# A change to a kernel

A Trainium2 kernel in raw Bass. Each change is traced through the code before it is run; then its result is given, and at the end why.

## The inputs

From the reference program:

~~~python
kernel_name = 'mk_macaron_d1_jaxref_r8_382a0a'
~~~

The reference program's inputs, by name, type and shape:

~~~text
L0_attn_x: float32 [1, 1024, 256]
L0_attn_Wq: float32 [256, 256]
L0_attn_Wk: float32 [256, 64]
L0_attn_Wv: float32 [256, 64]
L0_attn_Wo: float32 [256, 256]
L0_attn_bo: float32 [256]
L0_ffn_router_weight: float32 [8, 256]
L0_ffn_e_score_correction_bias: float32 [8]
L0_ffn_gate_w: float32 [8, 176, 256]
L0_ffn_up_w: float32 [8, 176, 256]
L0_ffn_down_w: float32 [8, 256, 176]
L0_ffn_shared_gate_w: float32 [352, 256]
L0_ffn_shared_up_w: float32 [352, 256]
L0_ffn_shared_down_w: float32 [256, 352]
~~~

## The kernel

This version passes the check below. Parts that the changes do not touch are left out, as marked.

~~~python
from contextlib import ExitStack
import concourse.bass as bass
from concourse import mybir
F32 = mybir.dt.float32
F32R = mybir.dt.float32r
BF16 = mybir.dt.bfloat16
I32 = mybir.dt.int32
ALU = mybir.AluOpType
ACT = mybir.ActivationFunctionType
AX_X = mybir.AxisListType.X
P = 128
T = 1024
TT = T // P
H = 256
HC = H // P
E = 8
NG = 4
I_MOE = 176
I_SHARED = 352
SH_BLOCKS = -(-I_SHARED // P)
RT_BLOCKS = E * I_MOE // P
BLOCKS = SH_BLOCKS + RT_BLOCKS
HALF = 512
STEPS = 2 * BLOCKS
WARM = 18
LAST = BLOCKS - 2
GU = 4 * P
WB = GU + H
SCALE = 2.5
EPS = 1e-5
HEADS = 16
KV = 4
QG = HEADS // KV
D = 16
UNITS = TT * KV
QK_SCALE = 0.25
NEG = -1e30
GR = 2 * D
C_WQ = 0
C_WK = C_WQ + HC * QG * P
C_WV = C_WK + HC * P
C_WO = C_WV + HC * KV * D
C_RW = C_WO + QG * H
C_END = C_RW + HC * E
def macaron_kernel(nc, x_in, w_blocks, w_small, row_kind, router_bias, out_bias, out):
    with ExitStack() as ctx:
        def sb(name, shape, dt=F32, stack=ctx):
            return stack.enter_context(nc.sbuf_tensor(name, shape, dt))
        def sem(name):
            return ctx.enter_context(nc.semaphore(name))
        psum = ctx.enter_context(nc.psum_tensor("psum", [P, 8, 512], F32))
        bank = [psum[:, i, :] for i in range(8)]
        x = sb("x", [P, TT, H])
        xh = sb("xh", [P, HC, T], F32R)
        xl = sb("xl", [P, HC, T], F32R)
# ... lines 56 to 61 left out
        ident = sb("ident", [P, P])
# ... lines 63 to 71 left out
        mv = sb("mv", [P, TT, 2])
        ve = sb("ve", [P, TT])
        lnv = sb("lnv", [P, TT])
        rs = sb("rs", [P, TT])
# ... lines 76 to 83 left out
            cwb = sb("cwb", [P, RT_BLOCKS + 1, T], F32, ffn_stack)
# ... lines 85 to 108 left out
            rexp = sb("rexp", [P, QG, KV, GR], F32, attn_stack)
            rden = sb("rden", [P, QG * P], F32, attn_stack)
            att = sb("att", [P, QG * P], F32, attn_stack)
            oh = sb("oh", [P, QG * P], F32R, attn_stack)
            ol = sb("ol", [P, QG * P], F32R, attn_stack)
        wsm = cwb[:, RT_BLOCKS - 2:RT_BLOCKS + 1, :].rearrange("p a b -> p (a b)")
        xn = act_h[:, :, :].rearrange("p a (b n) -> p (a b) n", n=H)
        cw_dram = nc.dram_tensor("cw_dram", (TT * E, P), F32, kind="Internal").ap()
        s_x = [sem(f"s_x{k}") for k in range(2)]
# ... lines 118 to 128 left out
        s_ve = sem("s_ve")
        s_ln = sem("s_ln")
        s_rs = sem("s_rs")
        s_xn = sem("s_xn")
        s_xt = sem("s_xt")
        s_xh = sem("s_xh")
        s_xl = sem("s_xl")
# ... lines 136 to 143 left out
        s_ones = sem("s_ones")
# ... lines 145 to 177 left out
        s_pal = [sem(f"s_pal{k}") for k in range(2)]
# ... lines 179 to 183 left out
        s_vr = [sem(f"s_vr{k}") for k in range(2)]
# ... lines 185 to 188 left out
        s_rden = sem("s_rden")
        s_att = sem("s_att")
        s_oh = sem("s_oh")
        s_ol = sem("s_ol")
        s_wo = sem("s_wo")
        s_x2 = sem("s_x2")
        s_out = sem("s_out")
        PAIRS = TT // 2
        block = ctx.enter_context(nc.Block())
        def small_part(k):
            return slice(k * C_RW // 3, (k + 1) * C_RW // 3)
        def block_cols(b, a, z):
# ... lines 201 to 215 left out
        N_CWB = [sum(len(expert_runs(b)) for b in range(RT_BLOCKS) if stage_of(b) == k) for k in range(3)]
# ... lines 217 to 287 left out
        def _(pool):
# ... lines 289 to 307 left out
            def low_gate_up(b, r, n):
                pool.wait_ge(s_guh, n)
                pool.tensor_tensor(wl[:, r, 0:GU], block_cols(b, 0, GU), wh[:, r, 0:GU].bitcast(F32),
                                   ALU.subtract).then_inc(s_gul, 1)
            def low_down(b, r, n):
                pool.wait_ge(s_dwh, n)
                pool.tensor_tensor(wl[:, r, GU:WB], block_cols(b, GU, WB), wh[:, r, GU:WB].bitcast(F32),
                                   ALU.subtract).then_inc(s_dwl, 1)
            def first_low_parts(f):
                for b in range(2):
                    low_gate_up(b, b, BLOCKS * f + b + 1)
                    low_down(b, b, BLOCKS * f + b + 1)
            def low_parts(f):
                n = BLOCKS * f + 1
                low_gate_up(2, 0, n + 2)
                with pool.Fori(1, LAST // 2) as j:
                    for k in range(2):
                        low_gate_up(2 * j + k + 1, 1 - k, n + 2 * j + k + 1)
                        low_down(2 * j + k, k, n + 2 * j + k)
                low_gate_up(LAST + 1, 1, n + LAST + 1)
                low_down(LAST, 0, n + LAST)
                low_down(LAST + 1, 1, n + LAST + 1)
# ... lines 330 to 356 left out
            def own_tile(j, k, first=False):
                u, s = 8 * j + k, k % 2
                if not (first and k < 2):
                    pool.wait_ge(s_av, u - 1)
                for w, there in ((0, s_pah[1]), (1, s_pal[1])):
                    pool.wait_ge(there, u + 1)
                    pool.tensor_tensor(idle_p[:, 2 * s + w:2 * s + w + 1], kinds[:, 0:1], kinds[:, 1:2], ALU.add)
                    pool.affine_select(out=pcur[:, s, w, :].rearrange("p (h q) -> p h q", h=QG),
                                       in_=pall[:, s, w, :].rearrange("p (h q) -> p h q", h=QG),
                                       compare_op=ALU.is_ge, fill=0.0, base=0,
                                       pattern=[[0, QG], [1, P]], channel_multiplier=-1).then_inc(s_pm, 1)
            def heads_low(i):
                pool.wait_ge(s_oh, i + 1)
                if not (isinstance(i, int) and i == 0):
                    pool.wait_ge(s_wo, i)
                pool.tensor_tensor(ol[:], att[:], oh[:].bitcast(F32), ALU.subtract).then_inc(s_ol, 1)
            def unit_pair(j, first=False):
                for k in range(8):
                    own_tile(j, k, first)
                    if k == 5:
                        heads_low(2 * j)
                    if k == 1 and not first:
                        heads_low(2 * j - 1)
            unit_pair(0, True)
            with pool.Fori(1, TT // 2) as j:
                unit_pair(j)
            heads_low(TT - 1)
            first_low_parts(1)
            low_parts(1)
        @block.scalar
        def _(act):
            def inv_std(p, h):
                ts = slice(h * TT // 2, (h + 1) * TT // 2)
                act.wait_ge(s_ve, 2 * p + h + 1)
                act.activation(lnv[:, ts], ve[:, ts], ACT.Ln).then_inc(s_ln, 1)
                act.wait_ge(s_ln, 4 * p + 2 * h + 1)
                act.activation(rs[:, ts], lnv[:, ts], ACT.Exp, scale=-0.5).then_inc(s_ln, 1)
            def highs(p, h):
                for b in (2 * h, 2 * h + 1):
                    act.wait_ge(s_xt, PAIRS * p + b + 1)
                    act.activation(xh[:, :, 2 * P * b:2 * P * (b + 1)],
                                   bank[b].rearrange("p (c n) -> p c n", c=HC), ACT.Copy).then_inc(s_xh, 1)
            def high_gate_up(b, r, last):
                if last is not None:
                    act.wait_ge(s_u, last + 1)
                act.activation(wh[:, r, 0:GU], block_cols(b, 0, GU), ACT.Copy).then_inc(s_guh, 1)
            def high_down(b, r, last):
                if last is not None:
                    act.wait_ge(s_down, last + 1)
                act.activation(wh[:, r, GU:WB], block_cols(b, GU, WB), ACT.Copy).then_inc(s_dwh, 1)
            def half_step(f, j, k, first=False, last=False):
                s = STEPS * f + 4 * j + k
                act.wait_ge(s_g, s + 1)
                if not first:
                    act.wait_ge(s_hl, s - 3)
                act.activation(act_h[:, k, :], bank[4 + 2 * (k % 2)], ACT.Silu).then_inc(s_silu, 1)
                if first:
                    if k == 3:
                        high_gate_up(2, 0, s - 1)
                elif last:
                    if k == 0:
                        high_gate_up(LAST + 1, 1, s - 1)
                elif k % 2 == 0:
                    high_gate_up(2 * j + k // 2 + 1, (k // 2 + 1) % 2, s - 1)
                if last and k == 3 and f == 0:
                    act.preload_act_table_set("natural_log_exp_and_others")
                act.wait_ge(s_h, s + 1)
                if not first:
                    act.wait_ge(s_down, s - 3)
                act.activation(hh[:, k, :], act_h[:, k, :], ACT.Copy).then_inc(s_hh, 1)
                if last:
                    if k < 2:
                        high_down(LAST + k, k, s - 2)
                elif k % 2 == 0 and not first:
                    high_down(2 * j + k // 2, k // 2, s - 2)
            def first_blocks(f, b):
                if f == 0:
                    act.wait_ge(s_w[b], 16)
                high_gate_up(b, b, STEPS * f - 2 + b if f else None)
                high_down(b, b, STEPS * f - 2 + b if f else None)
            def ffn(f):
                def split_small(k):
                    if f == 0:
                        act.activation(ah[:, small_part(k)], wsm[:, small_part(k)], ACT.Copy).then_inc(s_ah, 1)
                half_step(f, 0, 0, first=True)
                if f == 0:
                    act.wait_ge(s_small, 16)
                split_small(0)
                half_step(f, 0, 1, first=True)
                split_small(1)
                act.wait_ge(s_logit, f + 1)
                act.activation(r8[:, 0, :], r8[:, 1, :], ACT.Exp, scale=-1.0).then_inc(s_er, 1)
                half_step(f, 0, 2, first=True)
                split_small(2)
                if f == 0:
                    act.wait_ge(s_w[2], 16 * 4)
                half_step(f, 0, 3, first=True)
                half_step(f, 1, 0)
                act.wait_ge(s_cwt, f + 1)
                act.activation(cwt[:], bank[7][0:TT * E, 0:P], ACT.Copy).then_inc(s_cwc, 1)
                for k in range(1, 4):
                    half_step(f, 1, k)
                with act.Fori(2, LAST // 2) as j:
                    for k in range(4):
                        half_step(f, j, k)
                for k in range(4):
                    half_step(f, LAST // 2, k, last=True)
            act.preload_act_table_set("natural_log_exp_and_others")
            for h in range(2):
                inv_std(0, h)
                first_blocks(0, h)
                highs(0, h)
            act.wait_ge(s_router, 16)
            act.activation(rw[:, :, 0, :], wsm[:, C_RW:C_END].rearrange("p (c e) -> p c e", c=HC), ACT.Copy).then_inc(s_rh, 1)
            ffn(0)
            inv_std(1, 0)
            for h in range(2):
                a, z = h * TT // 2, (h + 1) * TT // 2
                if h == 0:
                    highs(1, 0)
                    inv_std(1, 1)
                act.wait_ge(s_kp, h + 1)
                act.activation(kh[:, HALF * h:HALF * (h + 1)], bank[4], ACT.Copy).then_inc(s_kh, 1)
                for g in range(QG):
                    n = QG * h + g
                    act.wait_ge(s_qp, n + 1)
                    if n >= 2:
                        act.wait_ge(s_qs, n - 1)
                    act.activation(qh[:, n % 2, :], bank[5 + g % 2], ACT.Copy, scale=QK_SCALE).then_inc(s_qh, 1)
                    if g % 2 == 0:
                        act.activation(qb[:, 0, :], bank[5], ACT.Copy, scale=kinds[:, 0:1]).then_inc(s_qb, 1)
                    if n == 1:
                        highs(1, 1)
                    if g == 1:
                        act.wait_ge(s_v, h + 1)
                        act.activation(vc[:, a + 1:z + 1, :, 0:D], vf[:, a + 1:z + 1, :, :], ACT.Copy).then_inc(s_vch, 1)
                    if g == 2:
                        act.wait_ge(s_vd, h + 1)
                        act.activation(vdc[:, a:z, :, 0:D], vd[:, a:z], ACT.Copy).then_inc(s_vch, 1)
            for b in range(2):
                first_blocks(1, b)
            def unit(j, k, first=False):
                u = 8 * j + k
                s = k % 2
                if not (first and k == 0):
                    probs_high(u - 1, 1 - s, first and k < 3)
                if not (first and k < 2):
                    act.wait_ge(s_pt[1], u - 1)
                if k % 4 == 0 and not first:
                    act.wait_ge(s_rexp, 2 * j + k // 4 - 1)
                for h in range(QG):
                    lo = (h % 2) * 2 * P
                    if h % 2 == 0:
                        act.wait_ge(s_nm, 2 * u + h // 2 + 1)
                    i = act.activation(prob[:, s, h * P:(h + 1) * P], bank[2 * s + h // 2][:, lo:lo + P],
                                       ACT.Exp, bias=nmax[:, s, h:h + 1], accum_out=psums[:, k // 4, k % 4, h:h + 1])
                    if h % 2:
                        i.then_inc(s_exp[h // 2], 1)
                if k in (1, 5) and not (first and k == 1):
                    inverse_sums(2 * j + (-1 if k == 1 else 0))
                if k in (2, 6) and not (first and k == 2):
                    heads_high(2 * j + (-1 if k == 2 else 0))
            def probs_high(u, s, first):
                for b in range(2):
                    act.wait_ge(s_pt[b], u + 1)
                    if not first and b == 0:
                        act.wait_ge(s_av, u - 1)
                    act.activation(pall[:, s, 0, 2 * P * b:2 * P * (b + 1)], bank[4 + 3 * b][:, 0:2 * P], ACT.Copy)\
                       .then_inc(s_pah[b], 1)
            def inverse_sums(i):
                act.wait_ge(s_rt, i + 1)
                if not (isinstance(i, int) and i == 0):
                    act.wait_ge(s_att, i)
                act.activation(rden[:], bank[5], ACT.Copy).then_inc(s_rden, 1)
            def heads_high(i):
                act.wait_ge(s_att, i + 1)
                if not (isinstance(i, int) and i == 0):
                    act.wait_ge(s_wo, i)
                act.activation(oh[:], att[:], ACT.Copy).then_inc(s_oh, 1)
            for k in range(8):
                unit(0, k, True)
            with act.Fori(1, TT // 2) as j:
                for k in range(8):
                    unit(j, k)
            probs_high(UNITS - 1, 1, False)
            inverse_sums(TT - 1)
            heads_high(TT - 1)
            for h in range(2):
                inv_std(2, h)
                highs(2, h)
            ffn(1)
        @block.tensor
        def _(pe):
            def prep(p, h):
                if p == 0:
                    pe.wait_ge(s_pool, 6)
                for b in (2 * h, 2 * h + 1):
                    pe.wait_ge(s_xn, PAIRS * p + b + 1)
                    for c in range(HC):
                        for t in range(2):
                            at = (2 * c + t) * P
                            i = pe.transpose(bank[b][:, at:at + P], xn[:, 2 * b + t, c * P:(c + 1) * P], ident[:])
                    i.then_inc(s_xt, 1)
            def product(dst, left, right, n_left=None, first=True):
                pairs = [(0, 0), (0, 1), (1, 0)]
                chunks = len(left[0])
                for c in range(chunks):
                    for n, (a, b) in enumerate(pairs):
                        i = pe.matmul(dst, left[a][c], right[b][c], start=first and c == 0 and n == 0,
                                      stop=c == chunks - 1 and n == 2, skip_group_check=not first)
                return i
            def cols(w, at, n):
                return [w[:, at + c * n:at + (c + 1) * n] for c in range(HC)]
            def gate_up(f, j, k, t, r, first=False):
                s = STEPS * f + 4 * j + k
                if first:
                    pe.wait_ge(s_xl, PAIRS * 2 * f + 2 * t + 2)
                pe.wait_ge(s_gul, BLOCKS * f + 2 * j + r + 1)
                if not (first and k < 2):
                    pe.wait_ge(s_h, s - 1)
                for n, sm in ((0, s_g), (1, s_u)):
                    left = [[w[:, r, (2 * n + c) * P:(2 * n + c + 1) * P] for c in range(HC)] for w in (wh, wl)]
                    right = [[v[:, c, HALF * t:HALF * (t + 1)] for c in range(HC)] for v in (xh, xl)]
                    product(bank[4 + 2 * (k % 2) + n], left, right).then_inc(sm, 1)
# ... lines 581 to 598 left out
                                      rw[:, c, :, :].rearrange("p a e -> p (a e)"), start=n == 0, stop=n == 2 * HC - 1)
                i.then_inc(s_lp, 1)
            def ffn(f):
                gate_up(f, 0, 0, 0, 0, True)
                prep(2 * f, 1)
                gate_up(f, 0, 1, 0, 1, True)
                if f == 0:
                    pe.wait_ge(s_rl, 1)
                pe.wait_ge(s_xl, PAIRS * (2 * f + 1))
                logits()
                open_sums((0, 1))
                down(f, 0, 0, 0, 0)
                gate_up(f, 0, 2, 1, 0, True)
                down(f, 0, 1, 0, 1)
                gate_up(f, 0, 3, 1, 1, True)
                pe.wait_ge(s_logit, f + 1)
                open_sums((2, 3))
                gate_up(f, 1, 0, 0, 0)
                down(f, 0, 2, 1, 0)
                pe.wait_ge(s_h, STEPS * f + 4)
                pe.wait_ge(s_cw, f + 1)
                pe.transpose(bank[7][0:TT * E, 0:P], r8[:, 6, :], ident[:]).then_inc(s_cwt, 1)
                pe.wait_ge(s_cwc, f + 1)
                gate_up(f, 1, 1, 1, 0)
                down(f, 0, 3, 1, 1)
                def rest_of_pair(j):
                    gate_up(f, j, 2, 0, 1)
                    down(f, j, 0, 0, 0)
                    gate_up(f, j, 3, 1, 1)
                    down(f, j, 1, 1, 0)
                with pe.Fori(1, LAST // 2 - 1) as j:
                    rest_of_pair(j)
                    gate_up(f, j + 1, 0, 0, 0)
                    down(f, j, 2, 0, 1)
                    gate_up(f, j + 1, 1, 1, 0)
                    down(f, j, 3, 1, 1)
                z = LAST // 2
                rest_of_pair(z - 1)
                gate_up(f, z, 0, 0, 0)
                down(f, z - 1, 2, 0, 1)
                gate_up(f, z, 1, 0, 1)
                down(f, z - 1, 3, 1, 1)
                gate_up(f, z, 2, 1, 0)
                down(f, z, 0, 0, 0)
                down(f, z, 1, 0, 1)
                gate_up(f, z, 3, 1, 1)
                down(f, z, 2, 1, 0)
                down(f, z, 3, 1, 1)
# ... lines 647 to 649 left out
            for n in range(WARM):
                pe.matmul(bank[7], zeros[:, 0:P], zeros[:], start=True, stop=True)
            prep(0, 0)
            ffn(0)
            prep(1, 0)
            for h in range(2):
                pe.wait_ge(s_xl, PAIRS + 2 * h + 2)
                if h:
                    pe.wait_ge(s_kl, h)
                product(bank[4], parts(C_WK, P), xs(HALF * h, HALF * (h + 1))).then_inc(s_kp, 1)
                if h:
                    pe.wait_ge(s_v, h)
# ... lines 662 to 691 left out
            def turn(u, s, first=False):
                for b in range(2):
                    pe.wait_ge(s_exp[b], u + 1)
                    if not first:
                        pe.wait_ge(s_pal[b], u)
                    for h in range(2):
                        at = (2 * b + h) * P
                        i = pe.transpose(bank[4 + 3 * b][:, h * P:(h + 1) * P], prob[:, s, at:at + P], ident[:])
                    i.then_inc(s_pt[b], 1)
            def values(j, g, s, r, first=False):
                i = 2 * j + r
                pe.wait_ge(s_pal[1], 4 * i + g + 1)
                if g == 0:
                    pe.wait_ge(s_vr[r], 32 * (j + 1))
                    if not first:
                        pe.wait_ge(s_att, i)
                cs = slice(g * P, (g + 1) * P)
                for w in range(2):
                    o = g == 0 and w == 0
                    pe.matmul(bank[6], vprev[:, r, cs], pall[:, s, w, :], start=o, stop=False, skip_group_check=True)
                for w in range(2):
                    pe.wait_ge(s_pm, 8 * i + 2 * g + w + 1)
                    m = pe.matmul(bank[6], vdiff[:, r, cs], pcur[:, s, w, :], start=False, stop=g == KV - 1 and w == 1, skip_group_check=True)
                m.then_inc(s_av, 1)
            def turn_sums(i):
                pe.wait_ge(s_rexp, i + 1)
                if not (isinstance(i, int) and i == 0):
                    pe.wait_ge(s_x2, i)
                for h in range(QG):
                    m = pe.transpose(bank[5][:, h * P:(h + 1) * P], rexp[:, h, :, :].rearrange("p g r -> p (g r)"), ident[:])
                m.then_inc(s_rt, 1)
            def project(i):
                pe.wait_ge(s_ol, i + 1)
                left = [[v[:, h * P:(h + 1) * P] for h in range(QG)] for v in (oh, ol)]
                right = [[w[:, C_WO + h * H:C_WO + (h + 1) * H] for h in range(QG)] for w in (ah, al)]
                product(bank[5][:, 0:H], left, right).then_inc(s_wo, 1)
            def step(j, k, first=False):
                scores(j, k, first)
                if not (first and k == 0):
                    turn(8 * j + k - 1, (k + 1) % 2, first and k == 1)
                if k in (5, 1) and not (first and k == 1):
                    turn_sums(2 * j + (0 if k == 5 else -1))
                if not (first and k < 2):
                    values(j + (k - 2) // 8, (k - 2) % 4, k % 2, ((k - 2) // 4) % 2, first and k < 6)
                if k in (0, 4) and not (first):
                    project(2 * j + (-1 if k == 4 else -2))
            for k in range(8):
                if k == 1:
                    pe.wait_ge(s_kl, 2)
                    pe.wait_ge(s_qs, 2 * QG)
                step(0, k, True)
            with pe.Fori(1, TT // 2) as j:
                for k in range(8):
                    step(j, k)
            turn(UNITS - 1, 1)
            values(TT // 2 - 1, 2, 0, 1)
            project(TT - 2)
            turn_sums(TT - 1)
            values(TT // 2 - 1, 3, 1, 1)
            project(TT - 1)
            prep(2, 0)
            ffn(1)
        @block.vector
        def _(dve):
            links = [0]
            def link(i):
                links[0] += 1
                i.then_inc(s_dve, 1)
                dve.wait_ge(s_dve, links[0])
            def bn(h):
                for t in range(h * TT // 2, (h + 1) * TT // 2):
                    i = dve.bn_stats(bst[:, t, :], x[:, t, :])
                link(i)
            def variance(h):
                tiles = range(h * TT // 2, (h + 1) * TT // 2)
                ts = slice(tiles[0], tiles[-1] + 1)
                for t in tiles:
                    i = dve.bn_aggr(mv[:, t, :], bst[:, t, :])
                link(i)
                dve.tensor_scalar(ve[:, ts], mv[:, ts, 1], EPS, None, ALU.add).then_inc(s_ve, 1)
            def norm(p, h):
                tiles = range(h * TT // 2, (h + 1) * TT // 2)
                ts = slice(tiles[0], tiles[-1] + 1)
                dve.wait_ge(s_ln, 4 * p + 2 * h + 2)
                link(dve.scalar_tensor_tensor(out=nt[:, 0, ts], in0=ve[:, ts], scalar=-0.5, in1=rs[:, ts],
                                              op0=ALU.mult, op1=ALU.mult))
                link(dve.tensor_tensor(nt[:, 1, ts], nt[:, 0, ts], rs[:, ts], ALU.mult))
                link(dve.scalar_tensor_tensor(out=rs[:, ts], in0=nt[:, 1, ts], scalar=1.5, in1=rs[:, ts],
                                              op0=ALU.add, op1=ALU.mult))
                for b in (2 * h, 2 * h + 1):
                    for t in (2 * b, 2 * b + 1):
                        i = dve.tensor_scalar(xn[:, t, :], x[:, t, :], mv[:, t, 0:1], rs[:, t:t + 1],
                                              ALU.subtract, ALU.mult)
                    i.then_inc(s_xn, 1)
            def lows(p, h):
                for b in (2 * h, 2 * h + 1):
                    dve.wait_ge(s_xh, PAIRS * p + b + 1)
                    cs = slice(2 * P * b, 2 * P * (b + 1))
                    dve.tensor_tensor(xl[:, :, cs], bank[b].rearrange("p (c n) -> p c n", c=HC),
                                      xh[:, :, cs].bitcast(F32), ALU.subtract).then_inc(s_xl, 1)
            def route_scores(f):
                dve.wait_ge(s_lp, f + 1)
                lg = bank[3][:, 0:2 * TT * E].rearrange("p (t a e) -> p t a e", a=2, e=E)
                link(dve.tensor_copy(v3(r8[:, 0, :], E), lg[:, :, 0, :]))
                dve.tensor_tensor(v3(r8[:, 1, :], E), lg[:, :, 1, :], v3(r8[:, 0, :], E), ALU.add).then_inc(s_logit, 1)
            def rank(vals, n, tie, above, equal, dst):
                a = vals.unsqueeze(3).to_broadcast([P, TT, n, n])
# ... lines 799 to 834 left out
            def half_step(f, j, k, row=None, meanwhile=None):
                s = STEPS * f + 4 * j + k
                h = act_h[:, k, :]
                dve.wait_ge(s_silu, s + 1)
                if row is not None:
                    n = s + 1 - 4 * (f + 1)
                    dve.tensor_tensor(h, h, row, ALU.mult).then_inc(s_cwm, 1)
                    dve.wait_ge(s_cwm, n)
                dve.wait_ge(s_u, s + 1)
                dve.tensor_tensor(h, bank[5 + 2 * (k % 2)], h, ALU.mult).then_inc(s_h, 1)
                if meanwhile:
                    meanwhile()
                dve.wait_ge(s_hh, s + 1)
                dve.tensor_tensor(hl[:, k, :], h, hh[:, k, :].bitcast(F32), ALU.subtract).then_inc(s_hl, 1)
            def finish(f, h):
                dve.wait_ge(s_down, STEPS * (f + 1) - 2 + 2 * h)
                for b in (2 * h, 2 * h + 1):
                    xs = x[:, 2 * b:2 * b + 2, :].rearrange("p t h -> p (t h)")
                    i = dve.scalar_tensor_tensor(out=xs, in0=bank[b], scalar=0.5, in1=xs, op0=ALU.mult, op1=ALU.add)
                    i.then_inc(s_fin, 1)
            def ffn(f):
                def row_of(b, t):
                    if isinstance(b, int):
                        b = max(b - SH_BLOCKS + 1, 0)
                        return cwb[:, b, HALF * t:HALF * (t + 1)]
                    return cwb[:, bass.ds(b - SH_BLOCKS + 1, 1), HALF * t:HALF * (t + 1)].rearrange("p a n -> p (a n)")
                def pair(j):
                    for k in range(4):
                        half_step(f, j, k, row_of(2 * j + k // 2, k % 2))
                half_step(f, 0, 0)
                half_step(f, 0, 1)
                route_scores(f)
                route_groups(f)
                half_step(f, 0, 2)
                route_experts(f)
                half_step(f, 0, 3)
                dve.wait_ge(s_ones, f + 1)
                half_step(f, 1, 0, row_of(2, 0))
                half_step(f, 1, 1, row_of(2, 1))
                dve.wait_ge(s_cwb[0], 16 * N_CWB[0] * (f + 1))
                half_step(f, 1, 2, row_of(3, 0))
                half_step(f, 1, 3, row_of(3, 1))
                dve.wait_ge(s_cwb[1], 16 * N_CWB[1] * (f + 1))
                with dve.Fori(2, 4) as j:
                    pair(j)
                dve.wait_ge(s_cwb[2], 16 * N_CWB[2] * (f + 1))
                with dve.Fori(4, LAST // 2) as j:
                    pair(j)
                z = LAST // 2
                half_step(f, z, 0, row_of(LAST, 0))
                half_step(f, z, 1, row_of(LAST + 1, 0))
                half_step(f, z, 2, row_of(LAST, 1))
                finish(f, 0)
                if f == 0:
                    dve.wait_ge(s_fin, 2)
                    bn(0)
                half_step(f, z, 3, row_of(LAST + 1, 1), (lambda: variance(0)) if f == 0 else None)
                if f == 0:
                    norm(1, 0)
                finish(f, 1)
            dve.wait_ge(s_x[0], 16)
            bn(0)
            variance(0)
            norm(0, 0)
            dve.wait_ge(s_x[1], 16)
            bn(1)
            variance(1)
            lows(0, 0)
            norm(0, 1)
            lows(0, 1)
            ffn(0)
            def keys_low(h):
                cs = slice(HALF * h, HALF * (h + 1))
                dve.wait_ge(s_kh, h + 1)
                dve.tensor_tensor(kl[:, cs], bank[4], kh[:, cs].bitcast(F32), ALU.subtract).then_inc(s_kl, 1)
            def take_values(h):
                dve.wait_ge(s_vp, h + 1)
                dve.tensor_copy(vf[:, 1 + h * TT // 2:1 + (h + 1) * TT // 2, :, :],
                                bank[7][:, 0:TT // 2 * KV * D].rearrange("p (t g d) -> p t g d", t=TT // 2, g=KV)).then_inc(s_v, 1)
            def both_parts(h):
                for g in range(QG):
                    n = QG * h + g
                    dve.wait_ge(s_qh, n + 1)
                    if g % 2:
                        dve.tensor_scalar(qb[:, 1, :], bank[6], kinds[:, 0:1], None, ALU.mult).then_inc(s_qd, 1)
                        dve.wait_ge(s_qd, n // 2 + 1)
                    else:
                        dve.wait_ge(s_qb, n // 2 + 1)
                    dve.scalar_tensor_tensor(out=qs[:, g, HALF * h:HALF * (h + 1)],
                                             in0=qh[:, n % 2, :].bitcast(F32), scalar=kinds[:, 1:2], in1=qb[:, n % 2, :],
                                             op0=ALU.mult, op1=ALU.add).then_inc(s_qs, 1)
                    if n == 1:
                        lows(1, 1)
            lows(1, 0)
            dve.wait_ge(s_fin, PAIRS)
            bn(1)
            variance(1)
            keys_low(0)
            norm(1, 1)
            take_values(0)
            both_parts(0)
            keys_low(1)
            take_values(1)
            both_parts(1)
            def pick_max(j, k):
                u, s = 8 * j + k, k % 2
                for b in range(2):
                    v = bank[2 * s + b].rearrange("p (h w k) -> p h w k", h=2, w=2)
                    dve.wait_ge(s_qk[b], u + 1)
                    dve.memset(idle[:, 2 * s + b:2 * s + b + 1], 0.0)
                    dve.copy_predicated(v[:, :, 0, :], sel_q[:].bitcast(I32), v[:, :, 1, :]).then_inc(s_sel, 1)
                for b in range(2):
                    v = bank[2 * s + b].rearrange("p (h w k) -> p h w k", h=2, w=2)
                    dve.wait_ge(s_sel, 2 * u + b + 1)
                    dve.tensor_reduce(nmax[:, s, 2 * b:2 * b + 2], v[:, :, 0, :], AX_X, ALU.max, negate=True).then_inc(s_nm, 1)
            def probs_low(u, s):
                for b in range(2):
                    cs = slice(2 * P * b, 2 * P * (b + 1))
                    dve.wait_ge(s_pah[b], u + 1)
                    dve.tensor_tensor(pall[:, s, 1, cs], bank[4 + 3 * b][:, 0:2 * P], pall[:, s, 0, cs].bitcast(F32),
                                      ALU.subtract).then_inc(s_pal[b], 1)
            def invert_sums(i, k):
                dve.wait_ge(s_exp[1], 4 * i + 4)
                dve.reciprocal(rsums[:], psums[:, k, :, :]).then_inc(s_rd, 1)
                if not (isinstance(i, int) and i == 0):
                    dve.wait_ge(s_rt, i)
                dve.wait_ge(s_rd, i + 1)
                dve.tensor_copy(rexp[:], rsums[:].rearrange("p g h -> p h g").unsqueeze(3).to_broadcast([P, QG, KV, GR]))\
                   .then_inc(s_rexp, 1)
            def normalise(i):
                dve.wait_ge(s_av, 4 * i + 4)
                if not (isinstance(i, int) and i == 0):
                    dve.wait_ge(s_ol, i)
                dve.wait_ge(s_rden, i + 1)
                dve.tensor_tensor(att[:], bank[6], rden[:], ALU.mult).then_inc(s_att, 1)
            def add_heads(i):
                dve.wait_ge(s_wo, i + 1)
                xs = x[:, i, :] if isinstance(i, int) else x[:, bass.ds(i, 1), :].rearrange("p a n -> p (a n)")
                dve.tensor_tensor(xs, bank[5][:, 0:H], xs, ALU.add).then_inc(s_x2, 1)
            def step(j, k, first=False):
                pick_max(j, k)
                if not (first and k == 0):
                    probs_low(8 * j + k - 1, (k + 1) % 2)
                if k == 4:
                    invert_sums(2 * j, 0)
                if k == 0 and not first:
                    invert_sums(2 * j - 1, 1)
                if k == 5:
                    normalise(2 * j)
                if k == 1 and not first:
                    normalise(2 * j - 1)
                if k in (0, 4) and not first:
                    add_heads(2 * j + (-1 if k == 4 else -2))
            dve.wait_ge(s_pads, 2)
            for k in range(8):
                step(0, k, True)
            dve.wait_ge(s_xb, TT)
            with dve.Fori(1, TT // 2) as j:
                for k in range(8):
                    step(j, k)
            probs_low(UNITS - 1, 1)
            invert_sums(TT - 1, 1)
            add_heads(TT - 2)
            normalise(TT - 1)
            add_heads(TT - 1)
            dve.wait_ge(s_x2, TT)
            dve.memset(cwb[:, 0, :], 1.0).then_inc(s_ones, 1)
            bn(0)
            variance(0)
            norm(2, 0)
            bn(1)
            variance(1)
            lows(2, 0)
            norm(2, 1)
            lows(2, 1)
            ffn(1)
def _lay_out(np, a):
    def hidden_rows(shared, routed):
        pad = np.zeros((SH_BLOCKS * P - I_SHARED, H), np.float32)
        rows = np.concatenate([shared, pad, routed.reshape(E * I_MOE, H)])
        return rows.reshape(BLOCKS, P, H)
# ... lines 1016 to 1037 left out
def kernel(**inputs):
# ... lines 1039 to 1044 left out
    args = [nc.dram_tensor(k, v.shape, _mybir.dt.from_np(v.dtype), kind="ExternalInput").ap() for k, v in arrays.items()]
    out = nc.dram_tensor("out_dram", (1, T, H), F32, kind="ExternalOutput").ap()
# ... lines 1047 to 1049 left out
~~~

## The check

Each version is built for the chip and then run in the instruction-level simulator with its race detector on. The run must end, and the outputs must be finite and agree with the reference within bounds. A version can fail by a data race, a semaphore race, a deadlock, NaN or inf, wrong values, a read of memory that it has not written, or a refusal by the build. The simulator fills memory that was never written with NaN and refuses most reads of bytes that still belong to an earlier tile.

## Change 1, to the kernel above

~~~diff
--- before.py
+++ after.py
@@ -111,6 +111,7 @@
             att = sb("att", [P, QG * P], F32, attn_stack)
             oh = sb("oh", [P, QG * P], F32R, attn_stack)
             ol = sb("ol", [P, QG * P], F32R, attn_stack)
+            xn2 = sb("xn2", [P, 2, 2, H], F32, attn_stack)
         wsm = cwb[:, RT_BLOCKS - 2:RT_BLOCKS + 1, :].rearrange("p a b -> p (a b)")
         xn = act_h[:, :, :].rearrange("p a (b n) -> p (a b) n", n=H)
         cw_dram = nc.dram_tensor("cw_dram", (TT * E, P), F32, kind="Internal").ap()
@@ -194,6 +195,13 @@
         s_x2 = sem("s_x2")
         s_out = sem("s_out")
         PAIRS = TT // 2
+        LASTJ = TT // 2 - 1
+        def half_tiles(h):
+            return slice(h * TT // 2, (h + 1) * TT // 2)
+        def pair_tiles(b):
+            return slice(2 * b, 2 * b + 2)
+        def turn_bank(b):
+            return bank[(5, 5, 0, 1)[b]]
         block = ctx.enter_context(nc.Block())
         def small_part(k):
             return slice(k * C_RW // 3, (k + 1) * C_RW // 3)
@@ -370,32 +378,43 @@
                 if not (isinstance(i, int) and i == 0):
                     pool.wait_ge(s_wo, i)
                 pool.tensor_tensor(ol[:], att[:], oh[:].bitcast(F32), ALU.subtract).then_inc(s_ol, 1)
-            def unit_pair(j, first=False):
+            def unit_pair(j, first=False, between={}):
                 for k in range(8):
                     own_tile(j, k, first)
                     if k == 5:
                         heads_low(2 * j)
                     if k == 1 and not first:
                         heads_low(2 * j - 1)
+                    if k in between:
+                        between[k]()
             unit_pair(0, True)
-            with pool.Fori(1, TT // 2) as j:
+            with pool.Fori(1, LASTJ) as j:
                 unit_pair(j)
+            unit_pair(LASTJ, between={
+                0: lambda: low_gate_up(0, 0, BLOCKS + 1), 2: lambda: low_gate_up(1, 1, BLOCKS + 2),
+                3: lambda: low_down(0, 0, BLOCKS + 1), 6: lambda: low_down(1, 1, BLOCKS + 2)})
             heads_low(TT - 1)
-            first_low_parts(1)
+            pool.wait_ge(s_vr[1], 32 * TT // 2)
+            pool.memset(cwb[:, 0, :], 1.0).then_inc(s_ones, 1)
             low_parts(1)
         @block.scalar
         def _(act):
-            def inv_std(p, h):
-                ts = slice(h * TT // 2, (h + 1) * TT // 2)
-                act.wait_ge(s_ve, 2 * p + h + 1)
+            def inv_std(n, ts):
+                act.wait_ge(s_ve, n + 1)
                 act.activation(lnv[:, ts], ve[:, ts], ACT.Ln).then_inc(s_ln, 1)
-                act.wait_ge(s_ln, 4 * p + 2 * h + 1)
+                act.wait_ge(s_ln, 2 * n + 1)
                 act.activation(rs[:, ts], lnv[:, ts], ACT.Exp, scale=-0.5).then_inc(s_ln, 1)
             def highs(p, h):
                 for b in (2 * h, 2 * h + 1):
                     act.wait_ge(s_xt, PAIRS * p + b + 1)
                     act.activation(xh[:, :, 2 * P * b:2 * P * (b + 1)],
                                    bank[b].rearrange("p (c n) -> p c n", c=HC), ACT.Copy).then_inc(s_xh, 1)
+            def inv_std_pair(b):
+                inv_std(4 + b, pair_tiles(b))
+            def highs_pair(b):
+                act.wait_ge(s_xt, 2 * PAIRS + b + 1)
+                act.activation(xh[:, :, 2 * P * b:2 * P * (b + 1)], turn_bank(b).rearrange("p (c n) -> p c n", c=HC),
+                               ACT.Copy).then_inc(s_xh, 1)
             def high_gate_up(b, r, last):
                 if last is not None:
                     act.wait_ge(s_u, last + 1)
@@ -463,18 +482,18 @@
                     half_step(f, LAST // 2, k, last=True)
             act.preload_act_table_set("natural_log_exp_and_others")
             for h in range(2):
-                inv_std(0, h)
+                inv_std(h, half_tiles(h))
                 first_blocks(0, h)
                 highs(0, h)
             act.wait_ge(s_router, 16)
             act.activation(rw[:, :, 0, :], wsm[:, C_RW:C_END].rearrange("p (c e) -> p c e", c=HC), ACT.Copy).then_inc(s_rh, 1)
             ffn(0)
-            inv_std(1, 0)
+            inv_std(2, half_tiles(0))
             for h in range(2):
                 a, z = h * TT // 2, (h + 1) * TT // 2
                 if h == 0:
                     highs(1, 0)
-                    inv_std(1, 1)
+                    inv_std(3, half_tiles(1))
                 act.wait_ge(s_kp, h + 1)
                 act.activation(kh[:, HALF * h:HALF * (h + 1)], bank[4], ACT.Copy).then_inc(s_kh, 1)
                 for g in range(QG):
@@ -495,11 +514,13 @@
                         act.activation(vdc[:, a:z, :, 0:D], vd[:, a:z], ACT.Copy).then_inc(s_vch, 1)
             for b in range(2):
                 first_blocks(1, b)
-            def unit(j, k, first=False):
+            def unit(j, k, first=False, before=None):
                 u = 8 * j + k
                 s = k % 2
                 if not (first and k == 0):
                     probs_high(u - 1, 1 - s, first and k < 3)
+                if before:
+                    before()
                 if not (first and k < 2):
                     act.wait_ge(s_pt[1], u - 1)
                 if k % 4 == 0 and not first:
@@ -523,11 +544,11 @@
                         act.wait_ge(s_av, u - 1)
                     act.activation(pall[:, s, 0, 2 * P * b:2 * P * (b + 1)], bank[4 + 3 * b][:, 0:2 * P], ACT.Copy)\
                        .then_inc(s_pah[b], 1)
-            def inverse_sums(i):
+            def inverse_sums(i, at=bank[5]):
                 act.wait_ge(s_rt, i + 1)
                 if not (isinstance(i, int) and i == 0):
                     act.wait_ge(s_att, i)
-                act.activation(rden[:], bank[5], ACT.Copy).then_inc(s_rden, 1)
+                act.activation(rden[:], at, ACT.Copy).then_inc(s_rden, 1)
             def heads_high(i):
                 act.wait_ge(s_att, i + 1)
                 if not (isinstance(i, int) and i == 0):
@@ -535,15 +556,19 @@
                 act.activation(oh[:], att[:], ACT.Copy).then_inc(s_oh, 1)
             for k in range(8):
                 unit(0, k, True)
-            with act.Fori(1, TT // 2) as j:
+            with act.Fori(1, LASTJ) as j:
                 for k in range(8):
                     unit(j, k)
+            for k in range(8):
+                unit(LASTJ, k, before={3: lambda: highs_pair(0), 7: lambda: highs_pair(1)}.get(k))
+                if k in (0, 3, 6):
+                    inv_std_pair(k // 3)
             probs_high(UNITS - 1, 1, False)
-            inverse_sums(TT - 1)
+            highs_pair(2)
+            inverse_sums(TT - 1, bank[2])
             heads_high(TT - 1)
-            for h in range(2):
-                inv_std(2, h)
-                highs(2, h)
+            inv_std_pair(3)
+            highs_pair(3)
             ffn(1)
         @block.tensor
         def _(pe):
@@ -557,6 +582,13 @@
                             at = (2 * c + t) * P
                             i = pe.transpose(bank[b][:, at:at + P], xn[:, 2 * b + t, c * P:(c + 1) * P], ident[:])
                     i.then_inc(s_xt, 1)
+            def turn_pair(b):
+                pe.wait_ge(s_xn, 2 * PAIRS + b + 1)
+                for c in range(HC):
+                    for t in range(2):
+                        at = (2 * c + t) * P
+                        i = pe.transpose(turn_bank(b)[:, at:at + P], xn2[:, b % 2, t, c * P:(c + 1) * P], ident[:])
+                i.then_inc(s_xt, 1)
             def product(dst, left, right, n_left=None, first=True):
                 pairs = [(0, 0), (0, 1), (1, 0)]
                 chunks = len(left[0])
@@ -599,9 +631,6 @@
                                       rw[:, c, :, :].rearrange("p a e -> p (a e)"), start=n == 0, stop=n == 2 * HC - 1)
                 i.then_inc(s_lp, 1)
             def ffn(f):
-                gate_up(f, 0, 0, 0, 0, True)
-                prep(2 * f, 1)
-                gate_up(f, 0, 1, 0, 1, True)
                 if f == 0:
                     pe.wait_ge(s_rl, 1)
                 pe.wait_ge(s_xl, PAIRS * (2 * f + 1))
@@ -650,6 +679,9 @@
             for n in range(WARM):
                 pe.matmul(bank[7], zeros[:, 0:P], zeros[:], start=True, stop=True)
             prep(0, 0)
+            gate_up(0, 0, 0, 0, 0, True)
+            prep(0, 1)
+            gate_up(0, 0, 1, 0, 1, True)
             ffn(0)
             prep(1, 0)
             for h in range(2):
@@ -713,19 +745,19 @@
                     pe.wait_ge(s_pm, 8 * i + 2 * g + w + 1)
                     m = pe.matmul(bank[6], vdiff[:, r, cs], pcur[:, s, w, :], start=False, stop=g == KV - 1 and w == 1, skip_group_check=True)
                 m.then_inc(s_av, 1)
-            def turn_sums(i):
+            def turn_sums(i, at=bank[5]):
                 pe.wait_ge(s_rexp, i + 1)
                 if not (isinstance(i, int) and i == 0):
                     pe.wait_ge(s_x2, i)
                 for h in range(QG):
-                    m = pe.transpose(bank[5][:, h * P:(h + 1) * P], rexp[:, h, :, :].rearrange("p g r -> p (g r)"), ident[:])
+                    m = pe.transpose(at[:, h * P:(h + 1) * P], rexp[:, h, :, :].rearrange("p g r -> p (g r)"), ident[:])
                 m.then_inc(s_rt, 1)
-            def project(i):
+            def project(i, at=bank[5]):
                 pe.wait_ge(s_ol, i + 1)
                 left = [[v[:, h * P:(h + 1) * P] for h in range(QG)] for v in (oh, ol)]
                 right = [[w[:, C_WO + h * H:C_WO + (h + 1) * H] for h in range(QG)] for w in (ah, al)]
-                product(bank[5][:, 0:H], left, right).then_inc(s_wo, 1)
-            def step(j, k, first=False):
+                product(at[:, 0:H], left, right).then_inc(s_wo, 1)
+            def step(j, k, first=False, pair_0=False):
                 scores(j, k, first)
                 if not (first and k == 0):
                     turn(8 * j + k - 1, (k + 1) % 2, first and k == 1)
@@ -733,6 +765,8 @@
                     turn_sums(2 * j + (0 if k == 5 else -1))
                 if not (first and k < 2):
                     values(j + (k - 2) // 8, (k - 2) % 4, k % 2, ((k - 2) // 4) % 2, first and k < 6)
+                if pair_0:
+                    pe.wait_ge(s_xl, 2 * PAIRS + 1)
                 if k in (0, 4) and not (first):
                     project(2 * j + (-1 if k == 4 else -2))
             for k in range(8):
@@ -740,16 +774,29 @@
                     pe.wait_ge(s_kl, 2)
                     pe.wait_ge(s_qs, 2 * QG)
                 step(0, k, True)
-            with pe.Fori(1, TT // 2) as j:
+            with pe.Fori(1, LASTJ) as j:
                 for k in range(8):
                     step(j, k)
+            for k in range(8):
+                step(LASTJ, k, pair_0=k == 4)
+                if k in (2, 6):
+                    pe.wait_ge(s_rden, 2 * LASTJ + k // 4)
+                    turn_pair(k // 4)
             turn(UNITS - 1, 1)
-            values(TT // 2 - 1, 2, 0, 1)
+            values(LASTJ, 2, 0, 1)
+            turn_pair(2)
+            pe.wait_ge(s_xl, 2 * PAIRS + 2)
             project(TT - 2)
-            turn_sums(TT - 1)
-            values(TT // 2 - 1, 3, 1, 1)
-            project(TT - 1)
-            prep(2, 0)
+            turn_sums(TT - 1, bank[2])
+            values(LASTJ, 3, 1, 1)
+            pe.wait_ge(s_pal[0], UNITS)
+            pe.wait_ge(s_x2, TT - 1)
+            gate_up(1, 0, 0, 0, 0, True)
+            project(TT - 1, bank[3])
+            pe.wait_ge(s_att, TT)
+            pe.wait_ge(s_pal[1], UNITS)
+            gate_up(1, 0, 1, 0, 1, True)
+            turn_pair(3)
             ffn(1)
         @block.vector
         def _(dve):
@@ -758,31 +805,41 @@
                 links[0] += 1
                 i.then_inc(s_dve, 1)
                 dve.wait_ge(s_dve, links[0])
-            def bn(h):
-                for t in range(h * TT // 2, (h + 1) * TT // 2):
+            def tiles(ts):
+                return range(ts.start, ts.stop)
+            def bn(ts):
+                for t in tiles(ts):
                     i = dve.bn_stats(bst[:, t, :], x[:, t, :])
                 link(i)
-            def variance(h):
-                tiles = range(h * TT // 2, (h + 1) * TT // 2)
-                ts = slice(tiles[0], tiles[-1] + 1)
-                for t in tiles:
+            def variance(ts):
+                for t in tiles(ts):
                     i = dve.bn_aggr(mv[:, t, :], bst[:, t, :])
                 link(i)
                 dve.tensor_scalar(ve[:, ts], mv[:, ts, 1], EPS, None, ALU.add).then_inc(s_ve, 1)
-            def norm(p, h):
-                tiles = range(h * TT // 2, (h + 1) * TT // 2)
-                ts = slice(tiles[0], tiles[-1] + 1)
-                dve.wait_ge(s_ln, 4 * p + 2 * h + 2)
+            def norm(n, ts, to):
+                dve.wait_ge(s_ln, 2 * n + 2)
                 link(dve.scalar_tensor_tensor(out=nt[:, 0, ts], in0=ve[:, ts], scalar=-0.5, in1=rs[:, ts],
                                               op0=ALU.mult, op1=ALU.mult))
                 link(dve.tensor_tensor(nt[:, 1, ts], nt[:, 0, ts], rs[:, ts], ALU.mult))
                 link(dve.scalar_tensor_tensor(out=rs[:, ts], in0=nt[:, 1, ts], scalar=1.5, in1=rs[:, ts],
                                               op0=ALU.add, op1=ALU.mult))
-                for b in (2 * h, 2 * h + 1):
-                    for t in (2 * b, 2 * b + 1):
-                        i = dve.tensor_scalar(xn[:, t, :], x[:, t, :], mv[:, t, 0:1], rs[:, t:t + 1],
-                                              ALU.subtract, ALU.mult)
-                    i.then_inc(s_xn, 1)
+                for t in tiles(ts):
+                    i = dve.tensor_scalar(to(t), x[:, t, :], mv[:, t, 0:1], rs[:, t:t + 1], ALU.subtract, ALU.mult)
+                    if t % 2:
+                        i.then_inc(s_xn, 1)
+            def norm_half(p, h):
+                norm(2 * p + h, half_tiles(h), lambda t: xn[:, t, :])
+            def bn_pair(b):
+                dve.wait_ge(s_x2, 2 * b + 2)
+                bn(pair_tiles(b))
+                variance(pair_tiles(b))
+            def norm_pair(b):
+                norm(4 + b, pair_tiles(b), lambda t: xn2[:, b % 2, t % 2, :])
+            def lows_pair(b):
+                dve.wait_ge(s_xh, 2 * PAIRS + b + 1)
+                cs = slice(2 * P * b, 2 * P * (b + 1))
+                dve.tensor_tensor(xl[:, :, cs], turn_bank(b).rearrange("p (c n) -> p c n", c=HC),
+                                  xh[:, :, cs].bitcast(F32), ALU.subtract).then_inc(s_xl, 1)
             def lows(p, h):
                 for b in (2 * h, 2 * h + 1):
                     dve.wait_ge(s_xh, PAIRS * p + b + 1)
@@ -887,20 +944,20 @@
                 finish(f, 0)
                 if f == 0:
                     dve.wait_ge(s_fin, 2)
-                    bn(0)
-                half_step(f, z, 3, row_of(LAST + 1, 1), (lambda: variance(0)) if f == 0 else None)
+                    bn(half_tiles(0))
+                half_step(f, z, 3, row_of(LAST + 1, 1), (lambda: variance(half_tiles(0))) if f == 0 else None)
                 if f == 0:
-                    norm(1, 0)
+                    norm_half(1, 0)
                 finish(f, 1)
             dve.wait_ge(s_x[0], 16)
-            bn(0)
-            variance(0)
-            norm(0, 0)
+            bn(half_tiles(0))
+            variance(half_tiles(0))
+            norm_half(0, 0)
             dve.wait_ge(s_x[1], 16)
-            bn(1)
-            variance(1)
+            bn(half_tiles(1))
+            variance(half_tiles(1))
             lows(0, 0)
-            norm(0, 1)
+            norm_half(0, 1)
             lows(0, 1)
             ffn(0)
             def keys_low(h):
@@ -927,10 +984,10 @@
                         lows(1, 1)
             lows(1, 0)
             dve.wait_ge(s_fin, PAIRS)
-            bn(1)
-            variance(1)
+            bn(half_tiles(1))
+            variance(half_tiles(1))
             keys_low(0)
-            norm(1, 1)
+            norm_half(1, 1)
             take_values(0)
             both_parts(0)
             keys_low(1)
@@ -967,14 +1024,16 @@
                     dve.wait_ge(s_ol, i)
                 dve.wait_ge(s_rden, i + 1)
                 dve.tensor_tensor(att[:], bank[6], rden[:], ALU.mult).then_inc(s_att, 1)
-            def add_heads(i):
+            def add_heads(i, at=bank[5]):
                 dve.wait_ge(s_wo, i + 1)
                 xs = x[:, i, :] if isinstance(i, int) else x[:, bass.ds(i, 1), :].rearrange("p a n -> p (a n)")
-                dve.tensor_tensor(xs, bank[5][:, 0:H], xs, ALU.add).then_inc(s_x2, 1)
-            def step(j, k, first=False):
+                dve.tensor_tensor(xs, at[:, 0:H], xs, ALU.add).then_inc(s_x2, 1)
+            def step(j, k, first=False, between=None):
                 pick_max(j, k)
                 if not (first and k == 0):
                     probs_low(8 * j + k - 1, (k + 1) % 2)
+                if between:
+                    between()
                 if k == 4:
                     invert_sums(2 * j, 0)
                 if k == 0 and not first:
@@ -989,24 +1048,26 @@
             for k in range(8):
                 step(0, k, True)
             dve.wait_ge(s_xb, TT)
-            with dve.Fori(1, TT // 2) as j:
+            with dve.Fori(1, LASTJ) as j:
                 for k in range(8):
                     step(j, k)
+            bn_pair(0)
+            for k in range(8):
+                step(LASTJ, k, between=(lambda: lows_pair(0)) if k == 4 else None)
+                if k in (2, 5):
+                    bn_pair(k // 2)
+                if k in (1, 4, 7):
+                    norm_pair(k // 3)
+            lows_pair(1)
             probs_low(UNITS - 1, 1)
             invert_sums(TT - 1, 1)
+            lows_pair(2)
             add_heads(TT - 2)
             normalise(TT - 1)
-            add_heads(TT - 1)
-            dve.wait_ge(s_x2, TT)
-            dve.memset(cwb[:, 0, :], 1.0).then_inc(s_ones, 1)
-            bn(0)
-            variance(0)
-            norm(2, 0)
-            bn(1)
-            variance(1)
-            lows(2, 0)
-            norm(2, 1)
-            lows(2, 1)
+            add_heads(TT - 1, bank[3])
+            bn_pair(3)
+            norm_pair(3)
+            lows_pair(3)
             ffn(1)
 def _lay_out(np, a):
     def hidden_rows(shared, routed):
~~~

### Trace

1. Hunks, in order.
   - `xn2` [P,2,2,H] F32 joins `attn_stack`: 2·2·256·4 = 4096 bytes per partition.
   - New helpers: `LASTJ` = 3, `half_tiles`, `pair_tiles`, and `turn_bank` = banks 5, 5, 0, 1.
   - Pool: the loop ends at 3 and the last trip is unrolled with four low-part calls inside. The `cwb[:, 0, :]` memset (`s_ones`) moves here behind `s_vr[1]`.
   - ACT: `inv_std(n, ts)`, pair versions, `before` hooks, and `inverse_sums` from bank 2 at the end.
   - PE: `turn_pair` replaces `prep(2, …)`. The two first `gate_up` calls leave `ffn`. The last `turn_sums` goes to bank 2 and the last `project` to bank 3.
   - DVE: pair versions of `bn`, `variance`, `norm` and `lows`. The last `add_heads` reads bank 3. The `s_ones` memset is gone.

2. Do the counts agree? Before phase 2, `s_ve` = 4, `s_ln` = 8, and `s_xn`, `s_xt`, `s_xh`, `s_xl` = 8. `inv_std(4+b)` waits for `s_ve` 5+b, then its own `s_ln` 9+2b, and leaves 10+2b, which `norm(4+b)` awaits as `2 * n + 2`. The old halves map to n = 0..3 with the same values. `if t % 2` increments `s_xn` once per pair, as before. `turn_pair(b)` waits for 9+b. For p = 0, the PE order prep, gate_up, prep, gate_up, `ffn(0)` is the old one. Agreed.

3. x tiles. `bn_pair(b)` waits for `s_x2` ≥ 2b+2. Before trip 3, `add_heads` 0..3 are done, so 4 ≥ 2. After step 2, pair 1 needs 4. After step 5, pair 2 needs 6: `add_heads(4)` ran at k=0 and `add_heads(5)` at k=4. Pair 3 needs 8 after the last add. Could DVE wait on itself? Every needed add precedes its wait in DVE's own stream, so no.

4. Pair 0 and bank 5.
   - At PE k=0, `project(4)` writes bank 5. `turn_sums(5)` at k=1 waits for `s_x2` ≥ 5.
   - ACT's `inverse_sums(5)` at k=1 gives `s_rden` 6. After k=2, PE waits for `2 * LASTJ + k // 4` = 6, then `turn_pair(0)` writes bank 5.
   - Its `s_xn` 9 comes from DVE after step 1, which needs `s_ln` 10 from ACT after unit 0 and `s_rden` 6 from ACT unit 1. Neither needs PE past k=1.
   - ACT k=3 runs `probs_high(26)` (turn 26 is at PE k=3, after `turn_pair(0)`), then `highs_pair(0)`. DVE k=4 runs `lows_pair(0)`, `s_xl` 9. PE k=4 waits for 9 before `project(5)`.
   
   Nothing waits backwards, and both readers are out before the overwrite.

5. Pair 1 reuses bank 5. `turn_sums(6)` at k=5 waits for `s_x2` 6. `inverse_sums(6)` gives `s_rden` 7. After k=6, PE waits for 6+1 = 7 and runs `turn_pair(1)`. `s_xn` 10 comes from DVE after step 4, with `s_ln` 12 from ACT after unit 3 and `s_ve` 6 from DVE after step 2. ACT copies it at k=7, and DVE's `lows_pair(1)` after the loop gives `s_xl` 10. PE waits for `2 * PAIRS + 2` = 10 before `project(6)`. Meanwhile PE runs turn(31), which needs `s_pal` 31 from `probs_low(30)` in step 7, ahead of `lows_pair(1)`. No cycle.

6. Tail on PE.
   - `turn_pair(2)` writes bank 0, last used by unit 30; turn(30) waited for `s_exp[0]` 31. `s_xn` 11 comes from DVE after step 7.
   - `project(6)` needs `s_ol` 7, which pool gives at k=5 from `heads_high(6)` at ACT k=6, where `s_att` 7 is met.
   - `turn_sums(7, bank[2])` needs `s_rexp` 8 and `s_x2` 7. DVE's order is `probs_low(31)`, `invert_sums(7)`, `lows_pair(2)` and `add_heads(6)`. `lows_pair(2)` needs `s_xh` 11, and ACT's `highs_pair(2)` precedes `inverse_sums(7)`, so ACT is not stuck on `s_rt` 8 first.
   - Bank 2 belonged to unit 31; turn(31) waited for both `s_exp` at 32. That also frees bank 3 for `project(7)`.

7. Can the early `gate_up` calls collide with live banks? Step 0 writes banks 4 and 5. Bank 4's last readers are `probs_high(31)` and `probs_low(31)`, closed by `s_pal[0]` ≥ 32. Bank 5's is `add_heads(6)`, closed by `s_x2` ≥ 7. Step 1 writes banks 6 and 7: `normalise(7)` reads bank 6 (`s_att` 8), and bank 7 is closed by `s_pal[1]` 32. Both need `s_xl` ≥ 10, which covers columns 0..511 for t=0. `project(7)` between them needs `s_ol` 8, whose chain heads_low(7), heads_high(7), normalise(7), `s_rden` 8 and `s_rt` 8 starts before `gate_up`. Ordered.

8. `turn_pair(3)` uses bank 1 (unit 30, `s_exp[1]` waited) and `s_xn` 12. DVE reaches it through `s_wo` 8, `add_heads(7, bank[3])`, `s_x2` 8, and `s_ln` 16 from ACT after `heads_high(7)`. PE issued `project(7)` earlier, so no circle. Then `ffn(1)` waits for `s_xl` 12 before the logits. That follows every DVE and ACT read of banks 0..3, since DVE waited for `s_x2` 8 after reading bank 3. What `logits` and `open_sums` write is partly left out, but every tail reader of banks 0..3 has finished.

9. `xn2` slots. `norm_pair(2)` rewrites slot 0 at k=7. Its reader `turn_pair(0)` is ordered by `lows_pair(0)`'s wait on `s_xh` 9, behind `s_xt` 9. `norm_pair(3)` rewrites slot 1 after `lows_pair(1)` waited for `s_xh` 10. Each slot is written under `to(t)` with `t % 2` and read as `xn2[:, b % 2, t, …]`: same bytes. When FFN writes later fall on the attention region, ACT has waited for `s_xt` 12 and DVE for `s_xh` 12. The stack's total cannot be formed from the printed lines.

10. Weight low parts early. `low_gate_up(0, 0, BLOCKS + 1)` waits for `s_guh` BLOCKS+1, given by ACT's `first_blocks(1, 0)` before the units. That waited for `s_u` STEPS-1, the last reader of row 0; row 1 gets STEPS. `low_down` is gated the same way by `s_down`. The counter order is b=0 then b=1 on each of `s_gul` and `s_dwl`. `wl`'s allocation is left out. `wh` is already written before the units, and the same PE products read both.

11. Pool memset of `cwb[:, 0, :]`: does it destroy live attention data? It follows `heads_low(7)`, hence `s_oh` 8, `s_att` 8 and `s_av` 32, so scores and values have finished. `32 * TT // 2` = 128 equals `32 * (j + 1)` at j=3, so the wait is reachable. Still live are `oh`, `ol` and `xn2`, the last names of the attention stack. Row 0 opens `cwb`; the addresses between are not printed. `s_ones` 2 is needed only after `half_step(1, 0, 3)`, and the memset needs nothing from `ffn(1)`. Pool writing SBUF F32 is legal.

12. Legality and table sets. `lows_pair` and `add_heads` take one PSUM input each, within the limit of one that the Trainium skill's PSUM page states for VectorE. Ln and Exp interleave in the preloaded `natural_log_exp_and_others` set, which holds both by the activation page. PSUM writes are F32, and transposes stay inside 512 columns. `link` is not called inside the shortened Fori loop, so its Python count holds. `ve`, `rs` and `nt` slices are disjoint by pair, and reuse from phase 1 follows DVE's waits in `link` and on `s_ln`, and ACT's on `s_ve`.

13. Weighing: no fault was met. The riskiest new accesses are the Pool memset over attention memory, closed by `heads_low(TT - 1)` and `pool.wait_ge(s_vr[1], 32 * TT // 2)`, and bank 5's reuse, closed by `pe.wait_ge(s_xl, 2 * PAIRS + 1)` and its `+ 2` partner. Unprinted placement and the 4 KiB growth remain as residual risk. The forecast is a pass.

Verdict before the run: it passes the check (chance of passing: 83 in 100).

### Result

The version passed the check.

## Why change 1 passed

A near version deadlocked:

~~~text
DeadlockException: Deadlock detected!
simulate(): machine quiescent with 20 timeline(s) still parked — deadlock:
  core 0 I-1297: parked on SemWait { wait: SyncWait { sync_type: semaphore, id: 168, ant_name: Some("s_pt0"), wait_mode: sem_ge_imm, wait_value: Some(28), wait_reg: None }, receive_overhead_ns: 4 }
  core 0 I-249: parked on SemWait { wait: SyncWait { sync_type: semaphore, id: 127, ant_name: Some("s_cwc"), wait_mode: sem_ge_imm, wait_value: Some(2), wait_reg: None }, receive_overhead_ns: 0 }
[cut]
~~~

From that version to this one:

~~~diff
--- before.py
+++ after.py
@@ -758,5 +758,5 @@
                 right = [[w[:, C_WO + h * H:C_WO + (h + 1) * H] for h in range(QG)] for w in (ah, al)]
                 product(at[:, 0:H], left, right).then_inc(s_wo, 1)
-            def step(j, k, first=False):
+            def step(j, k, first=False, pair_0=False):
                 scores(j, k, first)
                 if not (first and k == 0):
@@ -766,4 +766,6 @@
                 if not (first and k < 2):
                     values(j + (k - 2) // 8, (k - 2) % 4, k % 2, ((k - 2) // 4) % 2, first and k < 6)
+                if pair_0:
+                    pe.wait_ge(s_xl, 2 * PAIRS + 1)
                 if k in (0, 4) and not (first):
                     project(2 * j + (-1 if k == 4 else -2))
@@ -777,7 +779,5 @@
                     step(j, k)
             for k in range(8):
-                if k == 4:
-                    pe.wait_ge(s_xl, 2 * PAIRS + 1)
-                step(LASTJ, k)
+                step(LASTJ, k, pair_0=k == 4)
                 if k in (2, 6):
                     pe.wait_ge(s_rden, 2 * LASTJ + k // 4)
~~~

The place most easily broken is the Tensor engine's wait for pair 0 in the last trip. `project(5)` overwrites bank 5, so `pe.wait_ge(s_xl, 2 * PAIRS + 1)` must reach 9 first. The ninth increment comes from `lows_pair(0)`, which the Vector engine reaches only after `pick_max(3, 4)` and `probs_low(27, 1)` in its own step 4. `pick_max` needs `s_qk` at 29, whose producer, likely `scores` of step 4, is left out. `probs_low(27, 1)` needs `s_pah` at 28, which needs `s_pt` at 28 from `turn(27)`, also in that step.

The near version put the wait before `step(LASTJ, k)`, ahead of both. The Tensor engine then waits for 9 while the Vector engine waits on work behind that wait. The message fits: `s_pt0` at 28 is the wait of `probs_high(27)` in the activation stream, which `turn(27)` should have met. The parked `s_cwc` at 2 belongs to `ffn(1)`, likely in a left-out consumer.

Here `if pair_0:` stands after `scores`, `turn` and `values` and before `project`, so everything `lows_pair(0)` needs is already issued. The rule, from the code: an in-order stream must issue what its wait's producer depends on before that wait.

On a chip. No chip run of this version is shown, and a pass in the simulator leaves that open.

The trace in hindsight. The forecast was right. Step 4 decided it, placing the wait for 9 before `project(5)` and finding that nothing waits backwards. It left untraced what the Vector engine must finish in step 4 first: `pick_max(3, 4)` and `probs_low(27, 1)`, the latter fed by `turn(27)`. That is the link the near version broke, so its reasons close the risk only partly. Steps 8, 10 and 11 leaned on left-out lines: `logits` and `open_sums`, the allocation of `wl`, and where `cwb` row 0 lies. The pass settles, for the simulator, the space doubt about `xn2` and the Pool memset.

To carry over. When a wait is added to an unrolled trip so that a bank can be reused, list what the producing engine executes before its increment in that same trip, and check that the waiting stream issues all of its inputs ahead of the wait.
